# A change to a kernel

A Trainium2 kernel in raw Bass. Each change is traced through the code before it is run; then its result is given, and at the end why.

## The inputs

From the reference program:

~~~python
kernel_name = 'mk_decoder_preln_d1_seqx_r8_63ef2a'
~~~

The reference program's inputs, by name, type and shape:

~~~text
x: float32 [16, 256, 128]
ctx_1024: float32 [16, 64, 128]
mask_1x1xSxS2_ik0: int32 [1, 1, 256, 64]
L0_attn_ln_g: float32 [128]
L0_attn_ln_b: float32 [128]
L0_attn_W_in: float32 [512, 128]
L0_attn_W_x: float32 [96, 256]
L0_attn_W_dt: float32 [256, 64]
L0_attn_b_dt: float32 [256]
L0_attn_W_out: float32 [128, 256]
L0_attn_conv_w: float32 [256, 1, 4]
L0_attn_conv_b: float32 [256]
L0_attn_A_log: float32 [256, 16]
L0_attn_D_param: float32 [256]
L0_attn_alpha: float32 [1]
L0_xattn_w_q: float32 [128, 128]
L0_xattn_b_q: float32 [128]
L0_xattn_w_k: float32 [128, 128]
L0_xattn_b_k: float32 [128]
L0_xattn_w_v: float32 [128, 128]
L0_xattn_b_v: float32 [128]
L0_xattn_w_o: float32 [128, 128]
L0_xattn_b_o: float32 [128]
L0_ffn_W1: float32 [8, 128, 512]
L0_ffn_b1: float32 [8, 512]
L0_ffn_W2: float32 [8, 512, 128]
L0_ffn_b2: float32 [8, 128]
L0_ffn_Wg: float32 [128, 8]
L0_ffn_bg: float32 [8]
~~~

## The kernel

This version passes the check below. Parts that the changes do not touch are left out, as marked.

~~~python
import concourse.bass as bass
from concourse import mybir
from contextlib import ExitStack
ALU = mybir.AluOpType
ACT = mybir.ActivationFunctionType
BF16 = mybir.dt.bfloat16
F32 = mybir.dt.float32
I32 = mybir.dt.int32
U32 = mybir.dt.uint32
AX = mybir.AxisListType
P = 128
BATCH, SEQ, D = 16, 256, 128
DI, NST, DTR, TAPS = 256, 16, 64, 4
KEYS, HEADS, HD = 64, 16, 8
EXPERTS, HID = 8, 512
NB = 2
TOK = NB * SEQ
NTT = TOK // P
ROUNDS = BATCH // NB
DT = DI // P
NC = 4
CHUNKS = NB * NST // NC
STEPS = CHUNKS * DT
# ... lines 24 to 28 left out
QT = SEQ // P
HC = HID // P
EPS = 1e-5
ROWS = BATCH * SEQ
# ... lines 33 to 61 left out
        self.sem, self.names = sem, names.split()
# ... lines 63 to 66 left out
def decoder(nc, x, ctx_in, mask, ln_g, ln_b, W_in, W_x, W_dt, b_dt, W_out, conv_w, conv_b, A_log, D_param,
            alpha, w_q, b_q, w_k, b_k, w_v, b_v, w_o, b_o, W1, b1, W2, b2, Wg, bg,
            c_ident, c_center, c_mean, c_pick, c_pickmax, c_blk, c_iota, out):
    with ExitStack() as es:
# ... lines 71 to 74 left out
        def sem(name):
            return es.enter_context(nc.semaphore(name))
# ... lines 77 to 84 left out
        E = sb("E", [P, NB, HP, SEQ])
# ... lines 86 to 97 left out
        wxT = sb("wxT", [P, DT, DTR + 1 + 2 * NST])
# ... lines 99 to 107 left out
        alog = sb("alog", [P, DT, NST])
        Aneg = sb("Aneg", [P, DT, NST])
        dpar = sb("dpar", [P, DT])
        alph = sb("alph", [P, 1])
        oner = sb("oner", [DTR + 1 + 2 * NST, 1])
# ... lines 113 to 134 left out
        hpad = sb("hpad", [P, NB, TAPS - 1 + SEQ])
        xh = sb("xh", [P, 2, DT, TOK])
        sres = sb("sres", [P, 2, DT, TOK])
        xdb = sb("xdb", [DTR + 1 + 2 * NST, TOK])
# ... lines 139 to 142 left out
        dA = sb("dA", [P, RING, NC, SEQ])
        prod = sb("prod", [P, RING, NC, SEQ])
        hst = sb("hst", [P, RING, NC, SEQ])
        BC = sb("BC", [P, BCR, 2, NC, SEQ])
        bcd = nc.dram_tensor("bcd", (2, NB, 2, NST, SEQ), F32).ap()
        gy = sb("gy", [P, DT, TOK])
        x1T = sb("x1T", [P, 2, TOK])
        cin = win_tap[:, :, :]
        cT = sb("cT", [P, ROUNDS, NB * KEYS])
        cT2 = sb("cT2", [P, NB, 2, KEYS])
        KT = sb("KT", [P, NB, KEYS])
        Kbd = sb("Kbd", [P, NB, HEADS, KEYS])
        Vg = sb("Vg", [P, NB, HP, GW])
        ones = sb("ones", [P, 2, GW])
        qT = sb("qT", [P, NB, SEQ])
# ... lines 158 to 160 left out
        mx = sb("mx", [P, NB * QT, HEADS])
        mpart = sb("mpart", [P, NB * QT, HEADS])
        nm = sb("nm", [P, NB * QT, 3, 32], BF16)
        nmT = sb("nmT", [96, NB * SEQ], BF16)
# ... lines 165 to 219 left out
        Rp = ps("Rp", [P, 3, 2, SEQ])
        U = Rp[:, 0:2, :, :].rearrange("p a n s -> p (a n) s")
        DTX = Rp[:, 2, :, :]
        mscratch = Rp[:, 0, :, :].rearrange("p n s -> p (n s)")[:, 0:NB * QT * HEADS].rearrange("p (t h) -> p t h", h=HEADS)
        Y = ps("Y", [P, DT, SEQ])
# ... lines 225 to 229 left out
        Yf = Y[:, :, :].rearrange("p d s -> p (d s)")
# ... lines 231 to 247 left out
        Aa = Marks(sem("Aa"), "xT sq ln rs ln2 rs2 h0 xh0 xh1 sr0 sr1 xd az ea L")
        Av = Marks(sem("Av"), "xn h0a dt")
        Hp = Marks(sem("Hp"), "cv0 cv1 wx dt")
        Ha = Marks(sem("Ha"), "xh0 xh1 xd az ea L")
        Hv = Marks(sem("Hv"), "dt")
        s_id = sem("s_id")
        s_tap = sem("s_tap")
        s_mix = sem("s_mix")
        s_b0 = sem("s_b0")
        s_tw = sem("s_tw")
        s_xres = sem("s_xres")
        s_bcs = sem("s_bcs")
        s_bc = [sem(f"s_bc{i}") for i in range(BCR)]
        s_dx = sem("s_dx")
        s_ex = sem("s_ex")
        s_u = sem("s_u")
        s_sc = sem("s_sc")
        s_pd = sem("s_pd")
# ... lines 266 to 271 stand in the diff
        Ta = Marks(sem("Ta"), "KT V sq ln rs q m e00 e01 e10 e11 ld rd x2")
        Tv = Marks(sem("Tv"), "xq " + " ".join(f"mx{i}a mx{i}b" for i in range(NB * QT)) + " ma mb mc me n")
        s_kb = sem("s_kb")
        s_cT = sem("s_cT")
        s_c2 = sem("s_c2")
        s_ct = sem("s_ct")
        s_bg = sem("s_bg")
        s_dg = sem("s_dg")
        Fp = Marks(sem("Fp"), "g pf")
        Fa = Marks(sem("Fa"), "ln rs e")
        Fv = Marks(sem("Fv"), "nm lg mn " + " ".join(f"{w}{t}" for w in "ti" for t in range(NTT)) + " pk hot pos bs ch sf")
        Fg = Marks(sem("Fg"), "ml nl id gd e0 sl")
        s_id0 = sem("s_id0")
        s_sq = sem("s_sq")
        s_t = sem("s_t")
        s_k = sem("s_k")
        s_kp = sem("s_kp")
        s_kv = sem("s_kv")
# ... lines 290 to 357 left out
        LASTS = 2 * STEPS
        def rounds(body):
            for r in range(ROUNDS):
                for k in range(STEPS):
                    body(r, k)
        def lasts(slot, first, last):
            for n in range(first, min(last, LASTS)):
                slot(ROUNDS + n // STEPS, n % STEPS)
        def slots_of(j):
            return BEFORE + 2 * j, BEFORE + 2 * j + 1
        def group_of(r, k):
            return ((r - ROUNDS) * STEPS + k - BEFORE) // 2
        def ahead(r):
            return r + 2 < ROUNDS, r + 1 < ROUNDS
        def behind(r):
            return 1 <= r <= ROUNDS, 2 <= r <= ROUNDS + 1
        TRIO = ((0, 1), (4, 5)), ((2, 3), (6, 7))
        def soon(r, k):
# ... lines 376 to 381 stand in the diff
        def _(sp):
            def load_x(r):
                if r:
                    sp.wait_ge(Ap.sem, Ap.at("tr", r - 1))
                sp.dma_start(xin[:, :, :], xd[r * TOK:(r + 1) * TOK, :].rearrange("(n p) d -> p n d", p=P)).then_inc(s_x, 16)
            def load_contexts():
                sp.wait_ge(s_tw, 2)
                sp.dma_start(cin, cd.rearrange("(r p) d -> p r d", p=P)).then_inc(s_c, 16)
            def store_x2(r):
                sp.wait_ge(Ta.sem, Ta.all(r))
                sp.dma_start(x2d[r, :, :, :], x2).then_inc(s_x2, 16)
            def store_first_bc():
                sp.wait_ge(Ha.sem, Ha.at("xd", 0))
                sp.dma_start(bcd[0, 0, :, :, :].rearrange("o n s -> (o n) s"), xdb[DTR + 1:DTR + 1 + 2 * NST, 0:SEQ]).then_inc(s_bcs, 16)
                sp.wait_ge(s_bcs, 16)
            def store_bc(r):
                sp.wait_ge(Aa.sem, Aa.at("xd", r))
                b = 0 if r else 1
                sp.dma_start(bcd[r % 2, b:, :, :, :].rearrange("b o n s -> (o n) b s"),
                             xdb[DTR + 1:DTR + 1 + 2 * NST, late_half(r)].rearrange("p (b s) -> p b s", b=NB - b)).then_inc(s_bcs, 16)
                sp.wait_ge(s_bcs, 16 * (r + 2))
            def load_bc(r, j):
                b, c = divmod(j, NST // NC)
                g = r * CHUNKS + j
                if g >= BCR:
                    sp.wait_ge(s_pd, 2 * (g - BCR) + 2)
                src = bcd[r % 2, b, :, c * NC:(c + 1) * NC, :].rearrange("o n s -> o (n s)")
# ... lines 409 to 436 left out
            for o, landed in ((0, s_b0), (1, s_bc[0])):
                src = bcd[0, 0, o, 0:NC, :].rearrange("n s -> (n s)")
# ... lines 439 to 487 left out
            def load_results(i, c):
                at = slice(*PIECES[i])
# ... lines 490 to 508 left out
            sp.wait_ge(s_ex, ROUNDS * STEPS)
            free = (BCR - 1) * 2 * NC * SEQ // REC
            sp.wait_ge(s_pd, ROUNDS * STEPS - DT)
            for j in range(RINGS):
                if j == free:
                    sp.wait_ge(s_pd, ROUNDS * STEPS)
# ... lines 515 to 546 left out
        def _(pe):
# ... lines 548 to 564 left out
            def conv(r, d):
# ... lines 566 to 570 left out
                for k in range(TAPS):
                    m = mm(M[d][:, late_half(r)], winT[:, d * TAPS + k, :], hpad[:, 0 if r else 1:, k:k + SEQ], start=k == 0, stop=k == TAPS - 1)
                m.then_inc(Ap.sem, 1)
            def first_conv():
                pe.wait_ge(Aa.sem, Aa.at("h0", 0))
                pe.wait_ge(s_tw, 2)
                for d in range(DT):
                    for k in range(TAPS):
                        m = mm(M[d][:, 0:SEQ], winT[:, d * TAPS + k, :], hpad[:, 0, k:k + SEQ], start=k == 0, stop=k == TAPS - 1)
                    m.then_inc(Hp.sem, 1)
            def first_steps():
                pe.wait_ge(s_tc, MIXER - 2)
                pe.wait_ge(Ha.sem, Ha.at("xh1", 0))
                for d in range(DT):
                    m = mm(M[0][0:DTR + 1 + 2 * NST, 0:SEQ], wxT[:, d, :], xh[:, 0, d, 0:SEQ], start=d == 0, stop=d == DT - 1)
                m.then_inc(Hp.sem, 1)
                pe.wait_ge(Ha.sem, Ha.at("xd", 0))
                for d in range(DT):
                    m = mm(M[d][:, 0:SEQ], wdtT[:, d, :], dtr[:, 0:SEQ])
                m.then_inc(Hp.sem, 1)
            def gate_in(r):
                for d in range(DT):
                    pe.wait_ge(Aa.sem, Aa.at(f"xh{d}", r))
                    mm(M[d], winT[:, DT * TAPS + d, :], hpad[:, :, TAPS - 1:TAPS - 1 + SEQ]).then_inc(Ap.sem, 1)
            def x_proj(r):
                pe.wait_ge(Aa.sem, Aa.at("sr0", r))
                for d in range(DT):
                    m = mm(M[0][0:DTR + 1 + 2 * NST, late_half(r)], wxT[:, d, :], xh[:, r % 2, d, late_half(r)], start=d == 0, stop=d == DT - 1)
                m.then_inc(Ap.sem, 1)
            def direct(r, b):
                for d in range(DT):
                    mm(Y[:, d, :], diagD[:, d, :], xh[:, r % 2, d, b * SEQ:(b + 1) * SEQ], start=False, stop=False, skip_group_check=True)
            def steps_in(r):
                pe.wait_ge(Aa.sem, Aa.at("xd", r))
                for d in range(DT):
                    m = mm(M[d][:, late_half(r)], wdtT[:, d, :], dtr[:, late_half(r)])
                m.then_inc(Ap.sem, 1)
# ... lines 608 to 618 stand in the diff
                mm(T[0][:, :], ident[:, :], xres[:, r % 2, :], stop=False)
                pe.wait_ge(s_gy, NB * (r + 1))
                for d in range(DT):
                    m = mm(T[0][:, :], woutT[:, d, :], gy[:, d, :], start=False, stop=d == DT - 1)
                m.then_inc(s_wo, 1)
            def turn_contexts(n):
                if n == 0:
                    pe.wait_ge(s_c, 16)
                    pe.wait_ge(s_pre, NPRE + 1)
                else:
                    pe.wait_ge(s_k, 3)
                for t in range(4):
                    m = pe.transpose(T[n][:, t * P:(t + 1) * P], cin[:, 4 * n + t, :], ident[:, :])
                m.then_inc(s_ct, 1)
            def keys_values(r):
                pe.wait_ge(s_c2, r + 1)
                if r:
                    pe.wait_ge(Ta.sem, Ta.at("x2", r - 1))
                mm(T[1][:, 0:P], attT[:, 1, :], cT[:, r, :])
                for b in range(NB):
# ... lines 639 to 650 left out
            def scores(r, i):
# ... lines 652 to 654 left out
                for h in range(2):
# ... lines 656 to 659 left out
                    rows = slice(64 * h, 64 * h + 64)
# ... lines 661 to 663 left out
            def turn_max(r):
                pe.wait_ge(Tv.sem, Tv.at("me", r))
                for i in range(NB * QT):
                    m = pe.transpose(Tb[0:96, i * P:(i + 1) * P], nm[:, i, :, :], identb[:, :])
                m.then_inc(Tp.sem, 1)
            def scores_t(r, b, g):
                pe.wait_ge(Ta.sem, Ta.at(("m", "e00", "e01", "e10")[2 * b + g], r))
                for i in range(2):
                    for h in range(2):
                        hp, rows = TRIO[g][h][i], slice(64 * h, 64 * h + 64)
                        mm(T[h][:, i * SEQ:(i + 1) * SEQ], Kbd[rows, b, 2 * hp:2 * hp + 2, :], qT[rows, b, :],
                           start=i == 0, stop=False, skip_group_check=True)
                for i in range(2):
                    for h in range(2):
                        o, hp = T[h][:, i * SEQ:(i + 1) * SEQ], TRIO[g][h][i]
                        mm(o, selmax[:, hp, :], nmT[:, b * SEQ:(b + 1) * SEQ], start=False, stop=False, skip_group_check=True)
                        for t in range(QT):
                            m = mm(o[:, t * P:(t + 1) * P], mbias2[:, t, :, :], identb[:, :], start=False, stop=True,
                                   skip_group_check=True)
                m.then_inc(Tp.sem, 1)
            def values(r):
                pe.wait_ge(Ta.sem, Ta.at("e11", r))
                for b in range(NB):
                    for p in range(2):
                        for to, w in ((T[0], Vg[:, b, :, :]), (T[1], None)):
                            for j in range(P // GW):
                                hp = 2 * j + p
                                m = mm(to[j * GW:(j + 1) * GW, b * SEQ:(b + 1) * SEQ], ones[:, p, :] if w is None else w[:, hp, :],
                                       E[:, b, hp, :], start=p == 0, stop=p == 1, skip_group_check=True)
                m.then_inc(Tp.sem, 1)
            def att_out(r):
                pe.wait_ge(Tv.sem, Tv.at("n", r))
                for t in range(NTT):
                    to, tok = T[1][:, t * P:(t + 1) * P], slice(t * P, (t + 1) * P)
# ... lines 698 to 700 left out
            def scores_e(r):
# ... lines 702 to 708 left out
                for t in range(NTT):
                    to, tok = Gates[part_of(r)][:, t * (EXPERTS + 1):(t + 1) * (EXPERTS + 1)], slice(t * P, (t + 1) * P)
# ... lines 711 to 730 left out
            def slot(r, k):
                ln, nxt = ahead(r)
                prev, tail = behind(r)
# ... lines 734 to 751 left out
                if prev:
# ... lines 753 to 766 left out
                if prev and k == 5:
# ... lines 768 to 774 left out
                if prev:
# ... lines 776 to 788 left out
                if prev:
# ... lines 790 to 793 left out
            def drain(r, k):
                prev, tail = behind(r)
# ... lines 796 to 803 left out
                if prev:
# ... lines 805 to 819 left out
                if prev and k >= 14:
# ... lines 821 to 845 left out
            mm(T[0][:, SEQ + 8:SEQ + 8 + EXPERTS], center[:, :], wgs[:, :])
            mm(T[0][:, SEQ:SEQ + 1], attT[:, 3, :], bv[:, :]).then_inc(s_tr, 1)
# ... lines 848 to 861 left out
            def sums(r, k):
                if k >= LAG and r < ROUNDS:
                    sum_states(r, k - LAG)
                elif k < LAG and 1 <= r <= ROUNDS:
                    sum_states(r - 1, k - LAG + STEPS)
            def body(r, k):
                if r < ROUNDS - 1 or k < STEPS - RING + 1:
# ... lines 869 to 871 left out
            sum_states(ROUNDS - 1, STEPS - RING - 1)
# ... lines 873 to 877 left out
            def tile_in(j):
# ... lines 879 to 881 left out
                if j == 2:
                    pe.wait_ge(s_gy, NB * ROUNDS)
# ... lines 884 to 890 left out
            def tile_up(j):
                pe.wait_ge(s_in[j % RINGS], 16 * (j // RINGS + 1))
                pe.wait_ge(s_xg, j + 1)
                for half, (filled, emptied) in enumerate(((s_ua, s_ra), (s_ub, s_rb))):
                    if j >= 2:
                        pe.wait_ge(emptied, 2 * (j - 1))
                    for i in range(HC // 2):
                        c = half * HC // 2 + i
                        m = mm(Up[j % 2][half][:, i, :], w1r[:, j % RINGS, c * P:(c + 1) * P], xg[:, j % 2, :])
# ... lines 900 to 912 left out
            pe.wait_ge(s_sc, ROUNDS * STEPS)
            pe.wait_ge(s_tab, 1)
            tile_up(0)
            for k in range(STEPS - RING, STEPS):
# ... lines 917 to 927 left out
        def _(act):
# ... lines 929 to 937 left out
                A(rstd[:, :], rstd[:, :], ACT.Exp, scale=-0.5).then_inc(Aa.sem, 1)
                A(sq[:, :], M[1], ACT.Ln, bias=epsc[:, 1:2], scale=1.0 + EPS).then_inc(Aa.sem, 1)
                act.wait_ge(Aa.sem, Aa.at("ln2", r))
                A(sq[:, :], sq[:, :], ACT.Exp, scale=-0.5).then_inc(Aa.sem, 1)
            def att_square(r):
                act.wait_ge(Tp.sem, Tp.at("cen", r))
                A(sqt[:, :], T[0][:, :], ACT.Square, bias=ncbo[:, 0:1]).then_inc(Ta.sem, 1)
            def att_inverse_root(r):
                act.wait_ge(Tp.sem, Tp.at("var", r))
                A(rstdt[:, :], T[1][:, :], ACT.Ln, bias=epsc[:, 0:1]).then_inc(Ta.sem, 1)
                act.wait_ge(Ta.sem, Ta.at("ln", r))
                A(rstdt[:, :], rstdt[:, :], ACT.Exp, scale=-0.5).then_inc(Ta.sem, 1)
            def queries(r):
                act.wait_ge(Tp.sem, Tp.at("q", r))
                A(qT[:, :, :].rearrange("p b s -> p (b s)"), T[1][:, :], ACT.Identity, bias=bq[:, 0:1], scale=float(HD) ** -0.5).then_inc(Ta.sem, 1)
            def mixer_out(r):
                act.wait_ge(s_wo, r + 1)
# ... lines 955 to 960 stand in the diff
                    act.wait_ge(s_x2, 16 * r)
                    act.wait_ge(s_xs, 16 * 2 * NTT * r)
                A(x2, T[1][:, :].rearrange("p (t c) -> p t c", c=D), ACT.Copy).then_inc(Ta.sem, 1)
            def copy_x(r):
                act.wait_ge(Ap.sem, Ap.at("tr", r))
                if r:
                    act.wait_ge(s_xres, r)
                A(xT[:, :], M[1], ACT.Copy).then_inc(Aa.sem, 1)
            def scan_input(r):
                act.wait_ge(Av.sem, Av.at("h0a", r))
                A(hpad[:, :, TAPS - 1:], xn2[:, :].rearrange("p (b s) -> p b s", b=NB), ACT.Identity, bias=lnb[:, 0:1]).then_inc(Aa.sem, 1)
            def silus(r):
                for d in range(DT):
                    act.wait_ge(Ap.sem, Ap.at(f"cv{d}", r))
                    A(xh[:, r % 2, d, late_half(r)], M[d][:, late_half(r)], ACT.Silu, bias=convb[:, d:d + 1]).then_inc(Aa.sem, 1)
                for d in range(DT):
                    act.wait_ge(Ap.sem, Ap.at(f"rs{d}", r))
                    A(sres[:, r % 2, d, :], M[d], ACT.Silu).then_inc(Aa.sem, 1)
                act.preload_act_table_set(EXP_LN)
            def copy_xd(r):
# ... lines 981 to 983 left out
                A(xdb[:, late_half(r)], M[0][0:DTR + 1 + 2 * NST, late_half(r)], ACT.Identity, bias=oner[:, 0:1]).then_inc(Aa.sem, 1)
# ... lines 985 to 994 left out
            def first_half():
                half = slice(0, SEQ)
                for d in range(DT):
                    act.wait_ge(Hp.sem, Hp.at(f"cv{d}", 0))
                    A(xh[:, 0, d, half], M[d][:, half], ACT.Silu, bias=convb[:, d:d + 1]).then_inc(Ha.sem, 1)
                act.preload_act_table_set(EXP_LN)
                act.wait_ge(Hp.sem, Hp.at("wx", 0))
                A(xdb[:, half], M[0][0:DTR + 1 + 2 * NST, half], ACT.Identity, bias=oner[:, 0:1]).then_inc(Ha.sem, 1)
                act.wait_ge(Hp.sem, Hp.at("dt", 0))
                part = soft[:, :, half]
                A(part, Mb[:, :, half], ACT.Abs).then_inc(Ha.sem, 1)
# ... lines 1006 to 1009 left out
            def decays(r, k):
                g = r * STEPS + k
# ... lines 1012 to 1016 left out
                if k == (0 if r else STEPS // NB):
                    act.wait_ge(Av.sem, Av.at("dt", r))
                for i in range(NC):
                    m = A(dA[:, k % RING, i, 1:SEQ], dtm[:, r % 2, d, b * SEQ + 1:(b + 1) * SEQ], ACT.Exp,
                          scale=Aneg[:, d, c * NC + i:c * NC + i + 1])
                m.then_inc(s_ex, 1)
            def copy_contexts(n):
                act.wait_ge(s_ct, n + 1)
                A(cT[:, 4 * n:4 * n + 4, :], T[n][:, :].rearrange("p (r k) -> p r k", r=4), ACT.Copy).then_inc(s_cT, 1)
            def twice_contexts(r):
# ... lines 1027 to 1029 left out
                for b in range(NB):
                    m = A(cT2[:, b, :, :], cT[:, r, b * KEYS:(b + 1) * KEYS].unsqueeze(1).to_broadcast([P, 2, KEYS]), ACT.Copy)
                m.then_inc(s_c2, 1)
            def copy_kv(r):
# ... lines 1034 to 1036 left out
                A(KT[:, :, :], T[1][:, 0:P].rearrange("p (b k) -> p b k", b=NB), ACT.Identity, bias=bk[:, 0:1]).then_inc(Ta.sem, 1)
                if r:
                    act.wait_ge(Tp.sem, Tp.at("o", r - 1))
                vals = T[1][:, P:3 * P].rearrange("p (b g i h e) -> p b g i h e", b=NB, i=2, h=2, e=HD)
                to = Vg[:, :, :, :].rearrange("p b (g i) w -> p b g i w", i=2)
                for i in range(2):
                    for h in range(2):
                        c, rows = (2 * i + h) * HD, slice(64 * h, 64 * h + 64)
                        m = A(to[rows, :, :, i, c:c + HD], vals[rows, :, :, i, h, :], ACT.Copy)
                m.then_inc(Ta.sem, 1)
            def key_blocks(r, half):
                act.wait_ge(Ta.sem, Ta.at("KT", r))
                if r and half == 0:
                    act.wait_ge(Tp.sem, Tp.at("st11", r - 1))
                for h in range(half * HP, (half + 1) * HP):
                    m = A(Kbd[:, :, h, :], KT[:, :, :], ACT.Copy, scale=blk[:, h:h + 1])
                m.then_inc(s_kb, 1)
            def copy_max(r):
                act.wait_ge(Tp.sem, Tp.at("m", r))
                A(nmT[:, :], Tb[0:96, 0:NB * SEQ], ACT.Copy).then_inc(Ta.sem, 1)
# ... lines 1057 to 1090 left out
                if k == 1:
                    copy_xd(0)
                if k == 2:
                    log_part(0)
                if k == 3:
                    copy_x(1)
                    square_x(1)
                if k == 4:
                    inverse_roots_x(1)
            def slot(r, k):
                ln, nxt = ahead(r)
                prev, tail = behind(r)
                if r == 0:
                    first_round(k)
                    if k in (4, 5):
                        copy_contexts(k - 4)
                if tail:
                    if k < 2:
# ... lines 1109 to 1116 stand in the diff
                    att_out(r - 2)
                if prev:
                    if k == 5:
                        mixer_out(r - 1)
                    if k == 6:
                        copy_kv(r - 1)
                if tail and k == 6:
                    spreads(r - 2)
                if prev and k == 6:
                    key_blocks(r - 1, 0)
                    att_square(r - 1)
                if nxt and k == (6 if r else 7):
                    silus(r + 1)
                if prev and k == 6:
                    att_inverse_root(r - 1)
                if tail and k == 7:
                    expert_exps(r - 2)
                if nxt and k == (7 if r else 8):
                    copy_xd(r + 1)
                if prev and k == 8:
# ... lines 1137 to 1142 left out
                    square_x(r + 2)
                if prev and k == 14:
                    copy_max(r - 1)
                if ln and k == 14:
                    inverse_roots_x(r + 2)
                if prev and k >= 14:
                    exps(r - 1, 0, k - 14)
            def drain(r, k):
                prev, tail = behind(r)
                if tail:
                    if k < 2:
                        exps(r - 2, 1, k)
                    if k == 2:
                        weight_sums(r - 2)
                    if k == 5:
                        att_out(r - 2)
                    if k == 6:
                        spreads(r - 2)
                    if k == 9:
                        expert_exps(r - 2)
                if prev:
                    if k == 3:
                        twice_contexts(r - 1)
                    if k == 5:
                        mixer_out(r - 1)
                    if k == 6:
                        copy_kv(r - 1)
                        att_square(r - 1)
                    if k == 7:
                        att_inverse_root(r - 1)
                    if k == 9:
                        queries(r - 1)
                    if 7 <= k < 9:
                        key_blocks(r - 1, k - 7)
                    if k == 14:
                        copy_max(r - 1)
                    if k >= 14:
                        exps(r - 1, 0, k - 14)
            act.wait_ge(s_pre, 1)
            act.wait_ge(s_first, FIRST)
            copy_x(0)
            square_x(0)
            inverse_roots_x(0)
            act.wait_ge(s_mix, 16 * len(mixer_loads))
            def copy_weights(first, last):
                for i in range(first, last):
# ... lines 1189 to 1191 left out
                    if i == SCALED:
                        A(dst, v, ACT.Copy, scale=alph[:, 0:1]).then_inc(s_tc, 1)
                    elif isinstance(dst, int):
                        A(wxT[:, dst, 0:DTR], v[:, 0, 0:DTR], ACT.Copy)
                        A(wxT[:, dst, DTR + 1:], v[:, 0, DTR:], ACT.Copy).then_inc(s_tc, 1)
                    else:
                        A(dst, v, ACT.Copy).then_inc(s_tc, 1)
# ... lines 1199 to 1208 left out
            def body(r, k):
                g = r * STEPS + k + 3
                if g < ROUNDS * STEPS:
                    decays(*divmod(g, STEPS))
                slot(r, k)
            rounds(body)
            lasts(drain, 0, BEFORE)
            def tile_in(j):
                act.wait_ge(s_tt, j + 1)
                if j >= 2:
                    act.wait_ge(s_ub, j - 1)
                A(xg[:, j % 2, :], Turned[min(j, 2)], ACT.Copy).then_inc(s_xg, 1)
            def tile_relu(j):
                act.wait_ge(s_ua, j + 1)
                if j >= 2:
                    act.wait_ge(s_dn, j - 1)
                for i in range(HC // 2):
                    A(hid[:, j % 2, i, :], Up[j % 2][0][:, i, :], ACT.Relu, bias=b1r[:, j % RINGS, i:i + 1]).then_inc(s_ra, 1)
            tile_in(0)
            tile_in(1)
# ... lines 1229 to 1234 stand in the diff
                if j == PARTS[1].group:
                    act.wait_ge(s_wt, 2)
                    A(wt[:, 1, :], wt[:, 1, :], ACT.Exp).then_inc(s_wt, 1)
        @block.gpsimd
        def _(pool):
            TT = pool.tensor_tensor
            def residual(r):
                pool.wait_ge(Av.sem, Av.at("xn", r))
                if r >= 2:
                    pool.wait_ge(s_x1, r - 1)
                TT(xres[:, r % 2, :], xT[:, :], xn[:, :], ALU.add).then_inc(s_xres, 1)
            def times_c(r, k):
                g = r * STEPS + k
                pool.wait_ge(s_sc, g + 1)
                if g == 0:
                    pool.wait_ge(s_bc[0], 16)
                if g >= RING:
                    pool.wait_ge(s_ns, g - RING + 1)
                TT(prod[:, k % RING, :, :], hst[:, k % RING, :, :], BC[:, (k // 2) % BCR, 1, :, :], ALU.mult).then_inc(s_pd, 1)
            def fold(r, k):
# ... lines 1255 to 1260 stand in the diff
                if r:
                    pool.wait_ge(Fa.sem, Fa.at("e", r - 1))
                TT(lg[:, :, :], lg[:, :, :], x2o[:, :, RS:RS + 1].to_broadcast(wide), ALU.mult).then_inc(Fg.sem, 1)
                pool.wait_ge(Fg.sem, Fg.at("ml", r))
                TT(nl[:, :, :], bgn[:, :].unsqueeze(1).to_broadcast(wide), lg[:, :, :], ALU.subtract).then_inc(Fg.sem, 1)
            def row_ids(r):
                if r:
                    pool.wait_ge(s_xs, 16 * 2 * NTT * r)
                pool.tensor_copy(x2o[:, :, ID], ids[:, r, :]).then_inc(Fg.sem, 1)
            def picks(r):
                pool.wait_ge(Fv.sem, Fv.at(f"i{NTT - 1}", r))
                TT(gaps[:, r * NTT:(r + 1) * NTT], top[:, :, 1], top[:, :, 0], ALU.subtract).then_inc(Fg.sem, 1)
                pool.tensor_copy(x2o[:, :, E0], topi[:, :, 0]).then_inc(Fg.sem, 1)
            def row_slots(r):
                pool.wait_ge(Fv.sem, Fv.at("sf", r))
                if r:
                    pool.wait_ge(s_xs, 16 * 2 * NTT * r)
                pool.tensor_copy(slots[:, :, :], slotf[:, :, :]).then_inc(Fg.sem, 1)
            def scatter(r, n):
                t, c = divmod(n, 2)
                if n == 0:
                    pool.wait_ge(s_bl[r], 32 + 16 * (r in (0, SPLIT)))
                    pool.wait_ge(Fg.sem, Fg.at("sl", r))
                    pool.wait_ge(Fa.sem, Fa.at("rs", r))
                    pool.wait_ge(Ta.sem, Ta.at("x2", r))
                pool.indirect_dma_start(out=xsd[:, :], out_offset=bass.IndirectOffsetOnAxis(ap=slots[:, c, t:t + 1], axis=0),
                                        in_=x2o[:, t, :], in_offset=None).then_inc(s_xs, 16)
            def slot(r, k):
                ln, nxt = ahead(r)
                prev, tail = behind(r)
                if tail:
                    if k == 7:
                        row_ids(r - 2)
                    if k == (9 if r == ROUNDS - 1 else 8):
# ... lines 1295 to 1300 stand in the diff
                    if k == 14:
                        scatter(r - 2, 2)
                    if k == 15:
                        for n in range(3, 2 * NTT):
# ... lines 1305 to 1310 stand in the diff
                    if k == 7:
                        row_ids(r - 2)
                    if k == 10:
                        picks(r - 2)
                    if k == 12:
                        row_slots(r - 2)
            pool.memset(blank[:, :, :], 0.0).then_inc(s_bk, 1)
            pool.wait_ge(s_bk, 1)
            pool.memset(blank[:, :, ID:ID + 1], float(NOWHERE)).then_inc(s_bk, 1)
            pool.iota(idi[:, :, :], [[NTT, ROUNDS], [1, NTT]], base=0, channel_multiplier=ROUNDS * NTT).then_inc(s_id0, 1)
            pool.iota(counti[:, :], [[GROUP, PARTS[0].groups + 1]], base=0, channel_multiplier=0).then_inc(s_id0, 1)
            pool.wait_ge(s_id0, 2)
            pool.tensor_copy(rows[:, :], counti[:, :]).then_inc(s_id0, 1)
            pool.tensor_copy(ids[:, :, :], idi[:, :, :]).then_inc(s_id0, 1)
            pool.wait_ge(s_id0, 4)
            pool.wait_ge(s_w, WALL)
            pool.tensor_scalar(bgn[:, :], bgs[:, :], -1.0, None, ALU.mult).then_inc(s_bg, 1)
            pool.wait_ge(s_bg, 1)
# ... lines 1329 to 1335 stand in the diff
                if tail:
                    if k == 5:
                        scaled_logits(r - 2)
                    if k == 12:
                        row_slots(r - 2)
                    if k == 13 and r < ROUNDS - 1:
                        scatter(r - 2, 0)
                    if k == 12 and r == ROUNDS - 1:
                        for n in range(2 * NTT):
                            scatter(r - 2, n)
                for f in folds[k]:
                    fold(r, f)
                slot(r, k)
            rounds(body)
            lasts(drain, 0, BEFORE)
            def tile_back(j):
                pool.wait_ge(s_ys, j + 1)
                for i in range(GT):
# ... lines 1354 to 1357 left out
            for j in range(GROUPS):
# ... lines 1359 to 1362 left out
                for n in range(2 * NTT):
                    if j == group_of(ROUNDS, STEPS - 3) + n // 2:
                        scatter(ROUNDS - 2, n)
                    if j == group_of(ROUNDS + 1, STEPS - 2) + n:
# ... lines 1367 to 1369 left out
        def _(v):
# ... lines 1371 to 1389 left out
            def normed(r):
                v.wait_ge(Aa.sem, Aa.at("rs", r))
                v.tensor_tensor(xn[:, :], M[0], rstd[:, :], ALU.mult).then_inc(Av.sem, 1)
            def normed_input(r):
                v.wait_ge(Aa.sem, Aa.at("rs2", r))
                v.scalar_tensor_tensor(xn2[:, :], M[0], lng[:, 0:1], sq[:, :], ALU.mult, ALU.mult).then_inc(Av.sem, 1)
# ... lines 1396 to 1399 left out
            def first_steps():
                v.wait_ge(Ha.sem, Ha.at("L", 0))
                half = slice(0, SEQ)
                v.scalar_tensor_tensor(dtm[:, 0, :, half], Mb[:, :, half], 0.0, soft[:, :, half], ALU.max, ALU.add).then_inc(Hv.sem, 1)
            def steps_x(r, b):
# ... lines 1405 to 1408 left out
                if r or b:
                    v.wait_ge(s_u, r * STEPS + b * (STEPS // 2))
                half = slice(b * SEQ, (b + 1) * SEQ)
                v.tensor_tensor(DTX[:, :, :], dtm[:, r % 2, :, half], xh[:, r % 2, :, half], ALU.mult).then_inc(s_dx, 1)
            def inputs(r, k):
# ... lines 1414 to 1417 left out
                    v.wait_ge(Fv.sem, Fv.at("hot", r - 2))
                if r >= 2 and k == 13:
                    v.wait_ge(Fv.sem, Fv.at("ch", r - 2))
                if r == 0 and k == 0:
                    v.wait_ge(s_b0, 16)
                elif d == 0:
                    v.wait_ge(s_bc[(k // 2) % BCR], 16 * (r * (CHUNKS // BCR) + k // 2 // BCR + 1))
                if c == 0:
                    v.wait_ge(s_dx, r * NB + b + 1)
                if r or k:
                    v.wait_ge(s_sc, r * STEPS + k)
                v.tensor_tensor(U, BC[:, (k // 2) % BCR, 0, :, :], DTX[:, d, :].unsqueeze(1).to_broadcast([P, NC, SEQ]),
                                ALU.mult).then_inc(s_u, 1)
            def scan(r, k):
                g = r * STEPS + k
                v.wait_ge(s_ex, g + 1)
                v.wait_ge(s_u, g + 1)
                if g >= RING:
# ... lines 1436 to 1447 stand in the diff
            def maxima(r, i):
                for h in range(2):
                    v.wait_ge(Tp.sem, Tp.at(f"s{i}{'ab'[h]}", r))
                    v.tensor_reduce(mx[:, i, h * 8:h * 8 + 8], T[h][:, :].rearrange("p (h k) -> p h k", k=KEYS), AX.X, ALU.max).then_inc(Tv.sem, 1)
            def split_max(r):
                part = mpart[:, :, :] if r == ROUNDS - 1 else mscratch
                v.wait_ge(Tv.sem, Tv.at("mx3b", r))
                if r < ROUNDS - 1:
                    v.wait_ge(s_sc, (r + 1) * STEPS + 14)
                v.tensor_scalar(nm[:, :, 0, 0:HEADS], mx[:, :, :], -1.0, None, ALU.mult).then_inc(Tv.sem, 1)
                v.wait_ge(Tv.sem, Tv.at("ma", r))
                v.scalar_tensor_tensor(part, mx[:, :, :], -1.0, nm[:, :, 0, 0:HEADS], ALU.mult, ALU.subtract).then_inc(Tv.sem, 1)
                v.wait_ge(Tv.sem, Tv.at("mb", r))
                v.tensor_copy(nm[:, :, 1, 0:HEADS], part).then_inc(Tv.sem, 1)
                v.wait_ge(Tv.sem, Tv.at("mc", r))
                v.tensor_tensor(nm[:, :, 2, 0:HEADS], part, nm[:, :, 1, 0:HEADS], ALU.subtract).then_inc(Tv.sem, 1)
            def normalise(r):
# ... lines 1465 to 1467 left out
                v.tensor_tensor(oT[:, :], T[0][:, :], rden[:, :], ALU.mult).then_inc(Tv.sem, 1)
# ... lines 1469 to 1485 left out
            def select(r):
# ... lines 1487 to 1496 left out
                if r + 2 < ROUNDS:
                    v.wait_ge(s_sc, (r + 2) * STEPS + soon(r + 2, 10) + 1)
# ... lines 1499 to 1503 left out
            def places(r):
                v.wait_ge(Fp.sem, Fp.at("pf", r))
                if r + 2 < ROUNDS:
                    v.wait_ge(s_sc, (r + 2) * STEPS + 13)
# ... lines 1508 to 1513 left out
                v.tensor_tensor(chosen[:, :, :, :], hot[:, :, NTT:2 * NTT, :], placed[:, 0:NTT, :].unsqueeze(1).to_broadcast([P, 2, NTT, EXPERTS]),
                                ALU.mult).then_inc(Fv.sem, 1)
                v.wait_ge(Fv.sem, Fv.at("ch", r))
                if r:
                    v.wait_ge(Fg.sem, Fg.at("sl", r - 1))
                v.tensor_reduce(slotf[:, :, :], chosen[:, :, :, :], AX.X, ALU.add).then_inc(Fv.sem, 1)
            def middle(r, k):
                ln, nxt = ahead(r)
                prev, tail = behind(r)
                if r == 0 and k == 3:
                    steps(0)
                if r == 0 and k == 5:
                    normed(1)
                if nxt and k == (1 if r else 5):
                    normed_input(r + 1)
                if tail:
                    if k == 6:
# ... lines 1531 to 1538 stand in the diff
                    maxima(r - 1, 2)
                if k == 7 and r < ROUNDS:
                    steps_x(r, 1)
                if nxt and k == 15:
                    steps_x(r + 1, 0)
                if ln and k == 15:
                    normed(r + 2)
            def slot(r, k):
                ln, nxt = ahead(r)
                prev, tail = behind(r)
                if r == 0 and k in (1, 4):
# ... lines 1550 to 1557 stand in the diff
                    att_normed(r - 1)
                if tail and k == soon(r, 10):
                    select(r - 2)
                if prev:
                    if k in (11, 12):
                        maxima(r - 1, k - 11)
                    if k == 13:
                        maxima(r - 1, 3)
                        split_max(r - 1)
                if tail and k == 12:
                    places(r - 2)
            def drain(r, k):
                prev, tail = behind(r)
                if tail:
                    if k == 3:
                        normalise(r - 2)
                    if k == 5:
                        logits(r - 2)
                    if k == 8:
                        least(r - 2)
                    if k == 10:
                        select(r - 2)
# ... lines 1580 to 1587 stand in the diff
                        maxima(r - 1, k - 10)
                    if k == 13:
                        split_max(r - 1)
            v.wait_ge(s_first, FIRST)
            v.wait_ge(s_tap, 16 * len(tap_loads))
            for d in range(DT):
                for k in range(TAPS):
                    v.tensor_scalar(win_tap[:, d * TAPS + k, :], win_nat[:, d, :], convw[:, d, k:k + 1], None, ALU.mult).then_inc(s_pre, 1)
            for i in range(2):
                v.wait_ge(s_tr, i + 1)
                v.tensor_copy(winT[:, i * TAPS:(i + 1) * TAPS, :], T[i][:, :].rearrange("p (n c) -> p n c", c=P)).then_inc(s_tw, 1)
            normed(0)
            normed_input(0)
            v.wait_ge(s_w, WALL)
            n = 1 + DT * TAPS
            def nxt_(ins):
                nonlocal n
                n += 1
# ... lines 1606 to 1610 left out
            nxt_(v.tensor_scalar(Aneg[:, :, :], Aneg[:, :, :], -1.0, None, ALU.mult))
            nxt_(v.tensor_scalar(keep[:, :, :], mask_i[:, :, :], 0.0, None, ALU.not_equal))
            nxt_(v.tensor_scalar(mbias[:, :, :], keep[:, :, :], -MASKED, MASKED, ALU.mult, ALU.add))
            for t in range(QT):
                nxt_(v.tensor_copy(mbias2[:, t, :, :], mbias[:, t, :].unsqueeze(1).to_broadcast([P, 2, KEYS])))
            nxt_(v.tensor_scalar(bq[:, :], bq[:, :], float(HD) ** -0.5, None, ALU.mult))
# ... lines 1617 to 1619 left out
            def attention_scale():
                v.wait_ge(s_tr, NTURN + 1)
                nxt_(v.tensor_tensor(bo[:, :], bo[:, :], T[0][:, SEQ:SEQ + 1], ALU.add))
            def routing_constants(k):
                if k == 1:
                    v.tensor_copy(cwg[:, 0:EXPERTS], T[0][:, SEQ + 8:SEQ + 8 + EXPERTS]).then_inc(s_kv, 1)
                    for i, part in enumerate(PARTS):
                        v.tensor_scalar(first[:, i, :], iota[:, :], float(part.region), float(part.base), ALU.mult, ALU.add).then_inc(s_kv, 1)
                    v.wait_ge(s_id0, 4)
                    v.tensor_tensor_scan(tri[:, :], onesb[:, :], ident[:, :], 0.0, ALU.mult, ALU.add).then_inc(s_kv, 1)
                    v.wait_ge(s_kv, 4)
                    v.tensor_tensor(tri[:, :], tri[:, :], ident[:, :], ALU.subtract).then_inc(s_k, 1)
                else:
                    v.wait_ge(s_kp, 1)
                    v.tensor_copy(wowg[:, :], T[1][:, 0:EXPERTS + 1]).then_inc(s_k, 1)
                    v.tensor_scalar(ncbo[:, :], T[1][:, P:P + 1], -1.0, None, ALU.mult).then_inc(s_k, 1)
# ... lines 1636 to 1644 left out
            def group_table(i):
# ... lines 1646 to 1653 left out
                at = slice(part.group, part.group + n)
# ... lines 1655 to 1663 left out
                if i == 0:
                    v.wait_ge(s_sc, ROUNDS * STEPS)
# ... lines 1666 to 1668 left out
                then(v.tensor_scalar(full, full, float(GROUP), None, ALU.mult))
                then(v.tensor_scalar(jump, full, -1.0, float(part.region), ALU.mult, ALU.add))
                then(v.tensor_tensor_scan(ends, onesb[:, 0:EXPERTS], full, 0.0, ALU.mult, ALU.add))
                then(v.tensor_tensor(pa, rows[:, 0:n].unsqueeze(2).to_broadcast(wide), ends.unsqueeze(1).to_broadcast(wide), ALU.is_ge))
                then(v.tensor_tensor(ps_, pa, jump.unsqueeze(1).to_broadcast(wide), ALU.mult))
# ... lines 1674 to 1678 left out
            def tile_norm(j):
# ... lines 1680 to 1683 left out
                for i in range(GT):
                    m = v.tensor_scalar(xl[:, j % 2, i, :], xr[:, n, i, 0:D], xr[:, n, i, NM:NM + 1], xr[:, n, i, RS:RS + 1], ALU.add, ALU.mult)
                m.then_inc(s_nm, 1)
                v.tensor_scalar(late[:, j % 2, :], xr[:, n, :, E0], expert[:, j:j + 1], float(ROWS), ALU.not_equal, ALU.mult).then_inc(s_late, 1)
# ... lines 1688 to 1703 left out
            def softmax_gaps():
# ... lines 1705 to 1708 left out
                v.tensor_tensor(wt[:, 1, :], gaps[:, :], wt[:, 0, :], ALU.mult).then_inc(s_wt, 1)
            def weights():
# ... lines 1711 to 1715 left out
                v.tensor_tensor(wt[:, 1, :], wt[:, 1, :], wt[:, 0, :], ALU.mult).then_inc(s_wt, 1)
                v.wait_ge(s_wt, 6)
            def results(i, c):
# ... lines 1719 to 1722 left out
                for t in range(a, b):
                    if c:
                        v.wait_ge(s_fin, a + t + 1)
                    v.scalar_tensor_tensor(acc[:, t, :], ys[c][:, t, :], wt[:, c, t:t + 1], acc[:, t, :], ALU.mult, ALU.add).then_inc(s_fin, 1)
# ... lines 1727 to 1757 left out
def constants():
    import numpy as np
    eye = np.eye(P, dtype=np.float32)
    pick = np.tile(np.eye(2 * NST, dtype=np.float32), (3, 1))
# ... lines 1762 to 1766 left out
def kernel(**inputs):
# ... lines 1768 to 1777 left out
    args.append(nc.dram_tensor("out_0", (BATCH, SEQ, D), _mybir.dt.float32, kind="ExternalOutput").ap())
# ... lines 1779 to 1781 left out
~~~

## The check

Each version is built for the chip and then run in the instruction-level simulator with its race detector on. The run must end, and the outputs must be finite and agree with the reference within bounds. A version can fail by a data race, a semaphore race, a deadlock, NaN or inf, wrong values, a read of memory that it has not written, or a refusal by the build. The simulator fills memory that was never written with NaN and refuses most reads of bytes that still belong to an earlier tile.

## Change 1, to the kernel above

~~~diff
--- before.py
+++ after.py
@@ -266,6 +266,7 @@
         s_fd = sem("s_fd")
         s_ns = sem("s_ns")
         s_gy = sem("s_gy")
+        s_yc = sem("s_yc")
         s_wo = sem("s_wo")
         s_x1 = sem("s_x1")
         Tp = Marks(sem("Tp"), "kv cen var q " + " ".join(f"s{i}a s{i}b" for i in range(NB * QT)) + " m st00 st01 st10 st11 o wo")
@@ -376,6 +377,9 @@
             return k - 1 if r == ROUNDS - 1 else k
         def late_half(r):
             return slice(0 if r else SEQ, TOK)
+        WHOLE = (3, 7, 11, 15)
+        def folded(r, k):
+            return r * (STEPS - len(WHOLE)) + sum(i not in WHOLE for i in range(k + 1))
         def step_of(k):
             return k // (STEPS // NB), (k // DT) % (NST // NC), k % DT
         @block.sync
@@ -608,11 +612,15 @@
             def sum_states(r, k):
                 b, c, d = step_of(k)
                 if c == 0 and d == 0 and (b or r):
-                    pe.wait_ge(s_gy, r * NB + b)
-                pe.wait_ge(s_fd, r * STEPS + k + 1)
-                for i in range(NC // 2):
+                    pe.wait_ge(s_yc, r * NB + b)
+                if k in WHOLE:
+                    pe.wait_ge(s_pd, r * STEPS + k + 1)
+                else:
+                    pe.wait_ge(s_fd, folded(r, k))
+                n = NC if k in WHOLE else NC // 2
+                for i in range(n):
                     m = mm(Y[:, d, :], ident[:, :], prod[:, k % RING, i, :], start=c == 0 and d == 0 and i == 0,
-                           stop=c == NST // NC - 1 and i == NC // 2 - 1, skip_group_check=True)
+                           stop=c == NST // NC - 1 and i == n - 1, skip_group_check=True)
                 m.then_inc(s_ns, 1)
             def mixer_out(r):
                 pe.wait_ge(s_xres, r + 1)
@@ -955,6 +963,11 @@
                 if r >= 2:
                     act.wait_ge(Fp.sem, Fp.at("g", r - 2))
                 A(x1T[:, r % 2, :], T[0][:, :], ACT.Identity, bias=bo[:, 0:1]).then_inc(s_x1, 1)
+            def copy_sums(r, b):
+                act.wait_ge(s_ns, r * STEPS + 8 * (b + 1))
+                if b == 0 and r:
+                    act.wait_ge(s_wo, r)
+                A(gy[:, :, b * SEQ:(b + 1) * SEQ], Y[:, :, :], ACT.Copy).then_inc(s_yc, 1)
             def att_out(r):
                 act.wait_ge(Tp.sem, Tp.at("wo", r))
                 if r:
@@ -1109,8 +1122,12 @@
                         exps(r - 2, 1, k)
                 if nxt and k == (1 if r else 5):
                     scan_input(r + 1)
+                if prev and k == 2 and r < ROUNDS:
+                    copy_sums(r - 1, 1)
                 if tail and k == 2:
                     weight_sums(r - 2)
+                if r < ROUNDS and k == 11:
+                    copy_sums(r, 0)
                 if prev and k == 5:
                     twice_contexts(r - 1)
                 if tail and k == 5:
@@ -1229,6 +1246,8 @@
             for j in range(GROUPS):
                 a, b = slots_of(j)
                 tile_relu(j)
+                if j == 0:
+                    copy_sums(ROUNDS - 1, 1)
                 if j + 2 < GROUPS:
                     tile_in(j + 2)
                 lasts(drain, a, b + 1)
@@ -1255,6 +1274,10 @@
                 pool.wait_ge(s_pd, r * STEPS + k + 1)
                 TT(prod[:, k % RING, 0:NC // 2, :], prod[:, k % RING, 0:NC // 2, :], prod[:, k % RING, NC // 2:NC, :], ALU.add).then_inc(s_fd, 1)
             wide = [P, NTT, EXPERTS]
+            def gate(r, b):
+                pool.wait_ge(s_yc, r * NB + b + 1)
+                half = slice(b * SEQ, (b + 1) * SEQ)
+                TT(gy[:, :, half], gy[:, :, half], sres[:, r % 2, :, half], ALU.mult).then_inc(s_gy, 1)
             def scaled_logits(r):
                 pool.wait_ge(Fa.sem, Fa.at("rs", r))
                 pool.wait_ge(Fv.sem, Fv.at("lg", r))
@@ -1295,6 +1318,10 @@
                         picks(r - 2)
                 if nxt and k == 8:
                     residual(r + 1)
+                if prev and k == 2:
+                    gate(r - 1, 1)
+                if k == 11 and r < ROUNDS:
+                    gate(r, 0)
                 if tail and r < ROUNDS - 1:
                     if k == 13:
                         scatter(r - 2, 1)
@@ -1305,6 +1332,8 @@
                             scatter(r - 2, n)
             def drain(r, k):
                 prev, tail = behind(r)
+                if prev and k == 2:
+                    gate(r - 1, 1)
                 if tail:
                     if k == 6:
                         scaled_logits(r - 2)
@@ -1329,7 +1358,7 @@
             for d in range(DT):
                 pool.tensor_scalar(diagD[:, d, :], ident[:, :], dpar[:, d:d + 1], None, ALU.mult).then_inc(s_dg, 1)
             residual(0)
-            folds = ((), (0,), (1, 2), (), (3, 4), (5,), (), (6, 7), (8,), (), (9,), (10,), (11, 12), (13,), (14,), (15,))
+            folds = ((), (0,), (1, 2), (), (4,), (5,), (), (6,), (8,), (), (9,), (10,), (12,), (13,), (14,), ())
             def body(r, k):
                 tail = behind(r)[1]
                 times_c(r, k)
@@ -1436,12 +1465,6 @@
                     v.wait_ge(s_pd, g - RING + 1)
                 v.tensor_tensor_scan(hst[:, k % RING].rearrange("p n s -> p (n s)"), dA[:, k % RING].rearrange("p n s -> p (n s)"),
                                      U.rearrange("p n s -> p (n s)"), 0.0, ALU.mult, ALU.add).then_inc(s_sc, 1)
-            def gate(r, b):
-                v.wait_ge(s_ns, r * STEPS + 8 * (b + 1))
-                if b == 0 and r:
-                    v.wait_ge(s_wo, r)
-                half = slice(b * SEQ, (b + 1) * SEQ)
-                v.tensor_tensor(gy[:, :, half], Y[:, :, :], sres[:, r % 2, :, half], ALU.mult).then_inc(s_gy, 1)
             def att_normed(r):
                 v.wait_ge(Ta.sem, Ta.at("rs", r))
                 v.scalar_tensor_tensor(xq[:, :], T[0][:, :], ncbo[:, 0:1], rstdt[:, :], ALU.add, ALU.mult).then_inc(Tv.sem, 1)
@@ -1531,8 +1554,6 @@
                         logits(r - 2)
                     if k == 8:
                         least(r - 2)
-                if k == 11 and r < ROUNDS:
-                    gate(r, 0)
                 if nxt and k == 12:
                     steps(r + 1)
                 if prev and k == 13:
@@ -1550,8 +1571,6 @@
                     routing_constants(k)
                 if r == 0 and k == 0:
                     attention_scale()
-                if prev and k == 2:
-                    gate(r - 1, 1)
                 if tail and k == 3:
                     normalise(r - 2)
                 if prev and k == 9:
@@ -1580,8 +1599,6 @@
                     if k == 12:
                         places(r - 2)
                 if prev:
-                    if k == 2:
-                        gate(r - 1, 1)
                     if k == 8:
                         att_normed(r - 1)
                     if 10 <= k < 14:
~~~

### Trace

1. The diff, in order.
- New semaphore `s_yc`.
- New `WHOLE = (3, 7, 11, 15)` and `folded(r, k)`.
- `sum_states` (PE): the Y-reuse wait moves from `s_gy` to `s_yc`. WHOLE steps wait `s_pd` and add four `prod` blocks; others wait `s_fd` at `folded` and add two.
- `copy_sums` (ACT): PSUM Y to SBUF `gy`, increments `s_yc`.
- ACT calls: slot k=2 (half 1 of r-1), slot k=11 (half 0 of r), and after `tile_relu(0)`.
- `gate` (Pool): `gy *= sres`, increments `s_gy`. Calls at slot k=2, slot k=11 and drain k=2.
- `folds` loses 3, 7, 11 and 15.
- DVE `gate` and its three calls are removed, with its waits on `s_ns` and `s_wo`.

2. Fold counts. The new table yields 0, 1, 2, 4, 5, 6, 8, 9, 10, 12, 13, 14: twelve per round, ascending. `folded(0,0)`=1, `folded(0,2)`=3, `folded(0,4)`=4, `folded(3,8)`=36+7=43, `folded(7,14)`=84+12=96. Total folds are 8*12=96. Each wait equals the count right after its own fold, and none exceeds the total. No fold precedes its product: each entry f in `folds[k]` has f ≤ k, after `times_c(r, k)`.

3. Are WHOLE steps summed correctly? `step_of(3)`=(0,1,1), `step_of(7)`=(0,3,1), `step_of(11)`=(1,1,1), `step_of(15)`=(1,3,1). None has c=0, so `start` is untouched by them. `i == n - 1` gives stop at i=3 for 7 and 15, and at i=1 for 6 and 14. Four unfolded blocks sum to what two folded blocks gave, up to fp32 rounding. PE waits `s_pd >= r*16+k+1`, incremented by `times_c` of exactly that step. Blocks 2 and 3 are written by that same instruction, so they are fresh.

4. Y's bits. Y is [P, 2, 256] fp32, 2 KiB, one bank. Only c=0, d=0, i=0 starts; by the Trainium skill's PSUM page the d=1 columns then find clear bits and overwrite. `direct` adds with `start=False` as before. This closes on unchanged flags.

5. Does `prod` get overwritten under PE's read? `times_c` waits `s_ns >= g - RING + 1`, and `m.then_inc(s_ns, 1)` now sits on the fourth matmul of a WHOLE step. Matmuls complete in program order, so that covers all four reads. No fold of a WHOLE step is left to write beside them.

6. Y between PE and ACT. `copy_sums(r,0)` waits `s_ns` 16r+8 and yields `s_yc` 2r+1; `copy_sums(r,1)` waits 16r+16 and yields 2r+2. ACT order is (0,0) at slot (0,11), (0,1) at (1,2), (1,0) at (1,11), up to (7,0) at (7,11), then (7,1) after `tile_relu(0)`: 16 increments. PE at (r=0,b=1) waits 1, at (r=3,b=0) waits 6, at (7,1) waits 15. Each is the copy of the previous half, so no PE write meets an ACT read in Y's bank. A later user, `tile_in(2)`, waits `s_gy` 16, which now implies `s_yc` 16.

7. `gy` between three engines. ACT writes half b; Pool waits `s_yc >= 2r+b+1` and multiplies in place; PE `mixer_out` waits `s_gy >= 2(r+1)`. Can ACT overwrite half 0 too early? It waits `s_wo >= r`, the increment of `mixer_out(r-1)`. Half 1 has no wait of its own, but `s_ns` 16r+16 requires PE to have passed the sum at b=1, which waited `s_yc` 2r+1, the completion of `copy_sums(r,0)` behind that `s_wo` wait. Ordered by semaphores on both halves. The Pool write is ordered too, since `s_wo` follows `s_gy`.

8. `sres` is now read by Pool. Written by `silus(r)`; Pool's `s_yc` follows ACT's `s_ns`, which follows PE's `steps_in` wait on `xd`, a later mark than `sr1`. The overwrite: `silus(r+1)` at ACT slot (r,6) writes the buffer that `gate(r-1,1)` reads. ACT `mixer_out(r-1)` at k=5 waits `s_wo >= r`, behind `s_gy >= 2r`, which is that gate. Closed by `act.wait_ge(s_wo, r + 1)` called with r-1.

9. Did the removed DVE waits order anything else? The scan's reuse of `hst` keeps its own `s_pd` wait; `maxima`, `att_normed` and `split_max` keep Tp, Ta and Tv waits. `xn` in `normed(r+2)` is protected through `act.wait_ge(s_xres, r)` in `copy_x`. Conversely `s_wo` no longer carries DVE's position directly, through a gate on DVE. `silus(r+1)` overwrites `xh` that `steps_x(r-1,1)` read; but `s_ns` 16r needs `s_pd`, then `s_sc`, then `s_u`, then `s_dx`, so that read is finished. No printed access is left loose.

10. Operand legality. ACT reads PSUM and writes SBUF fp32; `Copy` is in every table set. Pool touches only `gy` and `sres`, both SBUF, so the ban on Pool in PSUM is respected; this explains the split. Shapes are [P, 2, 256] on each side. `gy` is written by ACT before Pool's first read.

11. Hang at k=11? ACT blocks in slot (r,11) on sum 7, after decays for step 14 were issued. Sum 7 needs product 7, far behind Pool's position at 11. Pool blocks there with products 0 to 11 issued. The old DVE gate blocked at the same k in `middle`. Residual risk is a PE wait ahead of sum 7 on an ACT item queued behind the copy. The visible ACT items behind it are at k=14, and they follow the scores. LAG and the PE slot lines are left out.

12. Hang at k=2? Sum 15 needs product 15 of the previous round, issued before. ACT's blocked item behind the copy is `weight_sums`, consumed by `normalise` at DVE k=3, which formerly also stood behind the gate. ACT's exps at k<2 come before the copy. PE's first sum of round r waits `s_yc` 2r, after sum 15 in its own queue. No printed cycle.

13. The tail. PE runs `tile_up(0)` and only then sums `range(STEPS - RING, STEPS)`. ACT's `copy_sums(7,1)` stands after `tile_relu(0)`, which needs only that `tile_up(0)`, and before `tile_in(2)`, whose PE side waits `s_gy` 16. Putting it at ACT drain k=2 could have come too early or too late; the chosen place matches PE's order. Pool's `gate(7,1)` is at drain (8,2). If `tile_back(0)` stood before it and PE's `tile_in(2)` before the down projection of tile 0, a cycle would arise. BEFORE and those loop lines are left out, so this stays a risk and not a finding.

14. Forecast. Counts, buffers, bits and operand rules hold. No certain fault was found. The riskiest new access is Pool's in-place write of `gy`, closed by `pool.wait_ge(s_yc, r * NB + b + 1)` before it and ACT's `s_wo` wait after it. The remaining doubt is a deadlock in the tail, or an unseen wait on the old `s_fd` total. The version is expected to pass.

Verdict before the run: it passes the check (chance of passing: 77 in 100).

### Result

The version passed the check.

## Why change 1 passed

A near version deadlocked:

~~~text
DeadlockException: Deadlock detected!
simulate(): machine quiescent with 48 timeline(s) still parked — deadlock:
  core 0 I-10763: parked on SemWait { wait: SyncWait { sync_type: semaphore, id: 192, ant_name: Some("s_ys"), wait_mode: sem_ge_imm, wait_value: Some(1), wait_reg: None }, receive_overhead_ns: 0 }
  core 0 I-3788: parked on SemWait { wait: SyncWait { sync_type: semaphore, id: 186, ant_name: Some("s_xg"), wait_mode: sem_ge_imm, wait_value: Some(1), wait_reg: None }, receive_overhead_ns: 29 }
[cut]
~~~

From that version to this one:

~~~diff
--- before.py
+++ after.py
@@ -1123,5 +1123,5 @@
                 if nxt and k == (1 if r else 5):
                     scan_input(r + 1)
-                if prev and k == 2:
+                if prev and k == 2 and r < ROUNDS:
                     copy_sums(r - 1, 1)
                 if tail and k == 2:
@@ -1179,6 +1179,4 @@
                         expert_exps(r - 2)
                 if prev:
-                    if k == 2:
-                        copy_sums(r - 1, 1)
                     if k == 3:
                         twice_contexts(r - 1)
@@ -1249,4 +1247,6 @@
                 a, b = slots_of(j)
                 tile_relu(j)
+                if j == 0:
+                    copy_sums(ROUNDS - 1, 1)
                 if j + 2 < GROUPS:
                     tile_in(j + 2)
~~~

The easiest place to break is the tail. `copy_sums(7, 1)` waits `s_ns` for 7*16 + 16 = 128. On PE the last sums, `range(STEPS - RING, STEPS)`, come after `tile_up(0)`, and `tile_up(0)` waits `pe.wait_ge(s_xg, j + 1)`, that is 1. ACT raises `s_xg` in `tile_in(0)`. The copy must therefore stand behind `tile_in(0)` on ACT, and before PE needs `s_gy` 16. The placement after `tile_relu(0)`, under `if j == 0:`, does this. `tile_relu(0)` needs only `tile_up(0)`. PE's `tile_in(2)` waits `NB * ROUNDS`, and so does PE's `mixer_out(7)`, whose place in the queue is not printed.

The near version called the copy in ACT's `drain` at k=2. `lasts(drain, 0, BEFORE)` stands before `tile_in(0)`, so ACT waited for sums that PE had put behind a wait on ACT. The message's I-3788, parked on `s_xg` at value 1, fits `tile_up(0)`. BEFORE is not printed, but that wait value implies that it is above 2. I-10763, waiting for `s_ys` 1, is likely downstream: `tile_back(0)` is the only wait on `s_ys` printed. The rule comes from the code's queue order and the message.

Elsewhere, `s_yc` guards Y against PE, and `s_wo` guards `gy` against ACT's next write. Any run on a chip: not run.

The trace in hindsight. The forecast was right. Step 13 decided it: the copy stands after `tile_relu(0)` and before `tile_in(2)`. It left the drain placement at "could have come too early or too late"; the run shows too early, because the copy then precedes `tile_in(0)`, which the step did not name.

False: step 4, "This closes on unchanged flags". The `stop` expression changed to `i == n - 1`, so for k=7 and k=15 it moves from i=1 to i=3; `start` is what did not change, and the Trainium skill gives `last_mm` no effect. Also false: step 11, "The visible ACT items behind it are at k=14". `body` also issues `decays` at k=12; they are not needed by sum 7, which takes no decay later than step 7.

Step 8's order behind `steps_in` and step 11 rested on left-out PE slot lines; step 13's Pool risk rested on BEFORE and left-out loop lines. The pass settles the doubts about deadlock and about a wait on the old `s_fd` total, in the simulator.

To carry over. When an in-order engine takes over a copy that waits for another engine's last sums, list what that other engine waits for before those sums, and check that the copy does not stand ahead of the instruction that supplies it.
